# A change to a kernel

A Trainium2 kernel in raw Bass. Each change is traced through the code before it is run; then its result is given, and at the end why.

## The inputs

From the reference program:

~~~python
kernel_name = 'mk_sandwich_d1_jaxref_r8_5de0bf'
~~~

The reference program's inputs, by name, type and shape:

~~~text
L0_attn_x: float32 [4, 1024, 128]
L0_attn_ln_g: float32 [128]
L0_attn_ln_b: float32 [128]
L0_attn_wq: float32 [128, 1024]
L0_attn_bq: float32 [1024]
L0_attn_wk: float32 [128, 1024]
L0_attn_bk: float32 [1024]
L0_attn_wv: float32 [128, 1024]
L0_attn_bv: float32 [1024]
L0_attn_w0: float32 [1024, 128]
L0_attn_b0: float32 [128]
L0_ffn_router_w: float32 [8, 128]
L0_ffn_lora_down: float32 [8, 16, 128]
L0_ffn_lora_up: float32 [8, 128, 16]
~~~

## The kernel

This version passes the check below. Parts that the changes do not touch are left out, as marked.

~~~python
import concourse.bass as bass
from concourse import mybir
from contextlib import ExitStack
def sandwich_kernel(nc, x, ln_gb, w_pairs, qk_bias, bv, w0, b0, router_t, down_t, up_r, out, xnt_dram, sums_dram):
    fp32, fp32r, bf16 = mybir.dt.float32, mybir.dt.float32r, mybir.dt.bfloat16
    ALU = mybir.AluOpType
    ACT = mybir.ActivationFunctionType
    AX = mybir.AxisListType
    P = 128
    T, E = x.shape
    B = 4
    S = T // B
    QB = S // P
    HD = w0.shape[0]
    D = 64
    PAIRS = HD // P
    N = B * PAIRS
    STEPS = 2 * QB
    HALF = S // 2
    HB = QB // 2
    EXPERTS = router_t.shape[1]
    RANK = P // EXPERTS
    EPS = 1e-5
    SCALE = D ** -0.5
    MASKED = -1e30
    TURNS = [[(c, min(4, QB - k // 2 - c)) for c in range(0, QB - k // 2, 4)] for k in range(STEPS)]
    TURN0 = [sum(len(t) for t in TURNS[:k]) for k in range(STEPS)]
    NTURN = sum(len(t) for t in TURNS)
    EVACS = NTURN // 2
    EVACS0 = TURN0[STEPS // 2] // 2
    W_DMAS, STACK_DMAS = 4, 6
    A_LINKS, B_LINKS = 8, 21
    ctx = ExitStack()
    with ctx:
        def sb(name, shape, dt=fp32):
            return ctx.enter_context(nc.sbuf_tensor(name, shape, dt))
        def ps(name, shape, dt=fp32):
            return ctx.enter_context(nc.psum_tensor(name, shape, dt))
        def sem(name):
            return ctx.enter_context(nc.semaphore(name))
        ident = sb("ident", [P, P])
# ... lines 42 to 44 left out
        b0_row = sb("b0_row", [P, E])
# ... lines 46 to 52 left out
        wt = sb("wt", [P, 3, P])
        bias_col = sb("bias_col", [P, 2])
        bv_row = sb("bv_row", [P, P])
        w0_sb = sb("w0_sb", [P, E])
        xnt = sb("xnt", [P, S])
        q_raw = sb("q_raw", [P, S])
        k_raw = sb("k_raw", [P, S])
        q_low = sb("q_low", [P, S], fp32r)
        stacks = [sb(f"stacks{i}", [P, 6, S], fp32r) for i in range(2)]
        QA, QBS, KHA, KHB, KLA, KLB = range(6)
# ... lines 63 to 69 left out
        inv_sums = sb("inv_sums", [P, 2, QB])
# ... lines 71 to 77 left out
        x_a = sb("x_a", [P, QB, E])
        y_a = sb("y_a", [P, QB, E])
        z_a = sb("z_a", [P, QB, E])
        zt_a = sb("zt_a", [P, S])
        x_b = sb("x_b", [P, QB, E])
        res_b = sb("res_b", [P, QB, E])
        u_b = sb("u_b", [P, QB, E])
        u_t = sb("u_t", [P, S])
        dg_t = sb("dg_t", [P, S])
        stats = [sb(f"stats{i}", [P, QB, 6]) for i in range(5)]
        moments = [sb(f"moments{i}", [P, 7, QB]) for i in range(5)]
        sc = [ps(f"sc{i}", [P, S]) for i in range(2)]
        tp = [ps(f"tp{i}", [P, 512]) for i in range(2)]
        po = ps("po", [P, HALF])
        pp = ps("pp", [P, 512])
        s_small, s_const = sem("s_small"), sem("s_const")
        s_xa, s_xb = sem("s_xa"), sem("s_xb")
        s_da, s_db = sem("s_da"), sem("s_db")
        s_va, s_vb = sem("s_va"), sem("s_vb")
        s_pa, s_pb = sem("s_pa"), sem("s_pb")
        s_ya = sem("s_ya")
        s_dt, s_vt, s_pt = sem("s_dt"), sem("s_vt"), sem("s_pt")
        s_z = sem("s_z")
        s_zt = sem("s_zt")
        s_xnt = sem("s_xnt")
        s_xnt_out = sem("s_xnt_out")
        s_y = sem("s_y")
        s_r = sem("s_r")
        s_x1 = sem("s_x1")
        s_u = sem("s_u")
# ... lines 108 to 125 left out
        s_qk = sem("s_qk")
        s_q_out = sem("s_q_out")
        s_k_out = sem("s_k_out")
        s_q_high = sem("s_q_high")
        s_k_high = sem("s_k_high")
        s_cut = sem("s_cut")
        s_q_cut = sem("s_q_cut")
        s_k_cut = sem("s_k_cut")
        s_stack = sem("s_stack")
        s_v = sem("s_v")
        s_v_out = sem("s_v_out")
# ... lines 137 to 167 left out
        def reach(eng, semaphore, count):
            if not (isinstance(count, int) and count == 0):
                eng.wait_ge(semaphore, count)
        @block.sync
        def _(sp):
            def load_x(dst, c, done):
                sp.dma_start(dst[:], x[bass.ds(c * S, S), :].rearrange("(t p) e -> p t e", p=P)).then_inc(done, 16)
            def load_weights(n, with_x=True):
                p, b, column = n % PAIRS, (n // PAIRS) * S, (n % PAIRS) * P
                sp.dma_start(wt[:].rearrange("p a c -> p (a c)"),
                             w_pairs[bass.ds(p, 1), :, :].rearrange("o p n -> (o p) n")).then_inc(s_w, 16)
                sp.dma_start(bias_col[:], qk_bias[bass.ds(p, 1), :, :].rearrange("o p n -> (o p) n")).then_inc(s_w, 16)
                sp.dma_start(bv_row[:], bv[0:1, bass.ds(column, P)].to_broadcast([P, P])).then_inc(s_w, 16)
                if with_x:
                    sp.dma_start(xnt[:], xnt_dram[:, bass.ds(b, S)]).then_inc(s_w, 16)
            def build_stacks(n, parity):
                st, q_lo = stacks[parity][:].bitcast(fp32), q_low[:].bitcast(fp32)
                sp.wait_ge(s_q_cut, n + 1)
                sp.dma_start(st[D:P, QA, :], q_lo[0:D, :]).then_inc(s_stack, 16)
                sp.dma_start(st[0:D, QBS, :], q_lo[D:P, :]).then_inc(s_stack, 16)
                sp.wait_ge(s_k_cut, n + 1)
                for k in (KHA, KLA):
                    sp.dma_start(st[D:P, k, :], st[0:D, k, :]).then_inc(s_stack, 16)
                for k in (KHB, KLB):
                    sp.dma_start(st[0:D, k, :], st[D:P, k, :]).then_inc(s_stack, 16)
            def spread_sums(g):
                sp.wait_ge(s_inv, g + 1)
                sp.dma_start(sums_dram.rearrange("h p i -> p h i"), inv_sums[:]).then_inc(s_inv_out, 16)
                sp.wait_ge(s_inv_out, 16 * (g + 1))
                for h in range(2):
# ... lines 198 to 200 left out
            def spread_half(half):
                sp.wait_ge(s_inv, N + half)
                dram = sums_dram[half:half + 1, :, :].rearrange("o p i -> (o p i)").rearrange("(h p i) -> h p i", h=2, p=P)
                sp.dma_start(dram.rearrange("h p i -> p h i"), inv_sums[:, :, half * HB:(half + 1) * HB]).then_inc(s_inv_out, 16)
                sp.wait_ge(s_inv_out, 16 * (N + half))
                for h in range(2):
# ... lines 207 to 226 left out
            def pair(g, parity, first, last, side):
                i, c, after, before = side or (None, 0, False, False)
                if i == 0 and after:
                    load_x(x_b, c - 1, s_xb)
                if i == 0 and before:
                    load_x(x_a, c + 1, s_xa)
                if not first:
                    spread_sums(g - 1)
                if not last:
                    build_stacks(g + 1, 1 - parity)
                    sp.wait_ge(s_v_out, 2 * g + 4)
                    sp.wait_ge(s_k_out, 2 * g + 4)
                    load_weights((g + 2) % N)
                if not first:
                    sp.wait_ge(s_acc, 2 * g)
                if i == 3 and before:
                    sp.wait_ge(s_xnt, 2 * c + 4)
                sp.dma_start(w0_sb[:], w0[bass.ds((g % PAIRS) * P, P), :]).then_inc(s_w0, 16)
                if i == 3 and before:
                    store_xnt(c + 1, zt_a)
                    sp.wait_ge(s_xnt_out, 16 * (c + 2))
                if i == 3 and after:
                    store_result(c - 1)
# ... lines 250 to 260 left out
        def _(pool):
# ... lines 262 to 276 left out
            nc.gpsimd.affine_select(out=own[:], in_=own[:], compare_op=ALU.is_ge, fill=0.0, base=0,
                                    pattern=[[-RANK, EXPERTS]], channel_multiplier=1).then_inc(s_const, 1)
            pool.wait_ge(s_const, 2)
            nc.gpsimd.affine_select(out=own[:], in_=own[:], compare_op=ALU.is_ge, fill=0.0, base=RANK - 1,
                                    pattern=[[RANK, EXPERTS]], channel_multiplier=-1).then_inc(s_const, 1)
            def inverse_roots(norm, c):
                made, done, count = (s_va, s_pa, c * 2 + 1 + norm) if norm < 2 else (s_vb, s_pb, c * 3 + norm - 1)
                pool.wait_ge(made, count)
                m = moments[norm]
                nc.gpsimd.tensor_tensor(m[:, 6, :], m[:, 5, :], minus_half[:], ALU.pow).then_inc(done, 1)
                pool.wait_ge(done, count)
            def inverse_roots_of(norm, part, count):
                pool.wait_ge(s_vt, count)
                m = moments[norm]
                nc.gpsimd.tensor_tensor(m[:, 6, part], m[:, 5, part], minus_half[:, part], ALU.pow).then_inc(s_pt, 1)
                pool.wait_ge(s_pt, count)
            def start_acc(c):
                pool.wait_ge(s_ya, c + 1)
                nc.gpsimd.tensor_tensor(acc[:, bass.ds(c * QB, QB), :], y_a[:],
                                        b0_row[:].unsqueeze(1).to_broadcast([P, QB, E]), ALU.add).then_inc(s_y, 1)
                pool.wait_ge(s_y, c + 1)
            def add_x(c):
                pool.wait_ge(s_xb, 16 * (c + 1))
                pool.wait_ge(s_r, c + 1)
                nc.gpsimd.tensor_tensor(x_b[:], x_b[:], res_b[:], ALU.add).then_inc(s_x1, 1)
                pool.wait_ge(s_x1, c + 1)
            inverse_roots(0, 0)
            inverse_roots(1, 0)
            start_acc(0)
            def low(dst, src, hi):
                return nc.gpsimd.tensor_tensor(dst, src, hi.bitcast(fp32), ALU.subtract)
            def cut_q(n, parity, first):
                st = stacks[parity]
                pool.wait_ge(s_q_high, n + 1)
                if not first:
                    if isinstance(n, int) and n == 1:
                        pool.wait_ge(s_k_cut, 1)
                    else:
                        pool.wait_ge(s_norm, 2 * n - 3)
                    pool.wait_ge(s_stack, 16 * STACK_DMAS * n)
                low(q_low[0:D, :], q_raw[0:D, :], st[0:D, QA, :]).then_inc(s_cut, 1)
                pool.wait_ge(s_cut, 2 * n + 1)
                low(q_low[D:P, :], q_raw[D:P, :], st[D:P, QBS, :]).then_inc(s_q_cut, 1)
            def cut_k(n, parity):
                st = stacks[parity]
                if isinstance(n, int) and n <= 1:
                    pool.wait_ge(s_q_cut, n + 1)
                else:
                    reach(pool, s_norm, 2 * (n - 1))
                pool.wait_ge(s_k_high, n + 1)
                low(st[0:D, KLA, :], k_raw[0:D, :], st[0:D, KHA, :]).then_inc(s_cut, 1)
                pool.wait_ge(s_cut, 2 * n + 2)
                low(st[D:P, KLB, :], k_raw[D:P, :], st[D:P, KHB, :]).then_inc(s_k_cut, 1)
            def normalise(g, half, before, count):
                apart = isinstance(g, int) and g == N - 1
                if apart:
                    inv = inv_row[:, half * HALF:(half + 1) * HALF].rearrange("p (q i) -> p i q", i=HB)
                else:
                    inv = inv_row[:].rearrange("p (q i) -> p i q", i=QB)[:, half * HB:(half + 1) * HB, :]
                pool.wait_ge(before, count)
                if half == 0 or apart:
                    pool.wait_ge(s_inv_row, 32 * (g + 1 + half * apart))
                reach(pool, s_w0p, 2 * g)
                pool.wait_ge(s_o_out, 2 * g + 1 + half)
                q = slice(half * HALF, (half + 1) * HALF)
                nc.gpsimd.tensor_tensor(o_norm[:, q].rearrange("p (i q) -> p i q", q=P),
                                        o_raw[:, q].rearrange("p (i q) -> p i q", q=P),
                                        inv, ALU.mult).then_inc(s_norm, 1)
            cut_q(0, 0, True)
            cut_k(0, 0)
            def pair(g, parity, first, last, side):
                i, c, after, before = side or (None, 0, False, False)
                if (i == 1 and after) or (i == 2 and before):
                    pool.wait_ge(s_k_cut, g + 1)
                    if i == 1:
                        add_x(c - 1)
                    else:
                        start_acc(c + 1)
                if not first:
                    normalise(g - 1, 0, s_k_cut, N if last else g + 1)
                if not last:
                    cut_q(g + 1, 1 - parity, False)
                if not first:
                    normalise(g - 1, 1, *((s_norm, 2 * g - 1) if last else (s_q_cut, g + 2)))
                if i == 3 and after:
                    pool.wait_ge(s_norm, 2 * g)
                    inverse_roots(4, c - 1)
                if not last:
                    cut_k(g + 1, 1 - parity)
                roots = {0: [(2, c - 1)] * after + [(0, c + 1)] * before, 1: [(3, c - 1)] * after,
                         2: [(1, c + 1)] * before}.get(i)
                if roots:
                    pool.wait_ge(s_k_cut, g + 2)
                    for root in roots:
                        inverse_roots(*root)
            pairs(pool, pair)
            normalise(N - 1, 0, s_norm, 2 * N - 2)
            h0, h1 = slice(0, HB), slice(HB, QB)
            pool.wait_ge(s_norm, 2 * N - 1)
            inverse_roots_of(2, h0, 1)
            normalise(N - 1, 1, s_norm, 2 * N - 1)
            pool.wait_ge(s_norm, 2 * N)
            for count, (norm, part) in enumerate(((3, h0), (2, h1), (3, h1), (4, h0), (4, h1))):
                inverse_roots_of(norm, part, count + 2)
        @block.tensor
        def _(pe):
            def turn_four(src, a, bank=pp):
                for j in range(4):
                    last = nc.tensor.transpose(bank[:, j * P:(j + 1) * P], src[:, 4 * a + j, :], ident[:])
                return last
            def turn_z(c, a):
                pe.wait_ge(s_z, c + 1)
                turn_four(z_a, a).then_inc(s_zt, 1)
                return s_xnt, c * 2 + a + 1
            def turn_u(c, a, bank=pp, later=0):
                pe.wait_ge(s_u, c + 1 + later)
                turn_four(u_b, a, bank).then_inc(s_ut, 1)
                return s_ut_out, c * 2 + a + 1
            def logits(c, bank=pp):
                pe.wait_ge(s_first, c + 1)
                nc.tensor.matmul(bank[:, 0:EXPERTS], first_tok[:], router_sb[:], start=True, stop=True).then_inc(s_logit, 1)
                return s_lcopy, c + 1
            def project_down(c, a, bank=pp):
                pe.wait_ge(s_ut_out, c * 2 + a + 1)
                nc.tensor.matmul(bank[:, 0:512], down_sb[:], u_t[:, a * 512:(a + 1) * 512], start=True,
                                 stop=True).then_inc(s_down, 1)
                return s_dg, c * 2 + a + 1
            def project_up(c, a, bank=pp):
                pe.wait_ge(s_dg, c * 2 + a + 1)
                pe.wait_ge(s_upg, c + 1)
# ... lines 407 to 411 left out
                return s_f, c * 2 + a + 1
            pe.wait_ge(s_const, 3)
            pe.wait_ge(s_small, 16 * 5)
            pe.wait_ge(*turn_z(0, 0))
            pe.wait_ge(*turn_z(0, 1))
            def project(n, part):
                if part == 0:
                    pe.wait_ge(s_w, 16 * W_DMAS * (n + 1) - 16)
                c = part % 2
                nc.tensor.matmul(pp[:], wt[:, part // 2, :], xnt[:, c * HALF:(c + 1) * HALF],
                                 start=True, stop=True).then_inc(s_qk, 1)
            def project_v(n, c):
                for j in range(4):
                    t = 4 * c + j
                    last = nc.tensor.matmul(pp[:, j * P:(j + 1) * P], xnt[:, t * P:(t + 1) * P], wt[:, 2, :],
                                            start=True, stop=True)
                last.then_inc(s_v, 1)
            def scores(g, parity, k):
# ... lines 430 to 452 left out
            def outputs(g, parity, half, blocks):
# ... lines 454 to 459 left out
                if j == half * HB:
                    last.then_inc((s_pv0, s_pv1)[half], 1)
            def project_out(g, c, bank=pp):
                pe.wait_ge(s_norm, 2 * g + 1 + c)
                if c == 0:
# ... lines 465 to 467 left out
                    last = nc.tensor.matmul(bank[:, j * P:(j + 1) * P], o_norm[:, t * P:(t + 1) * P], w0_sb[:],
                                            start=True, stop=True)
                last.then_inc(s_w0p, 1)
            project(0, 0)
            pe.wait_ge(s_q_out, 1)
            project(0, 1)
            pe.wait_ge(s_q_out, 2)
            project(0, 2)
            pe.wait_ge(s_k_out, 1)
            project(0, 3)
            pe.wait_ge(s_k_out, 2)
            project_v(0, 0)
            pe.wait_ge(s_v_out, 1)
            project_v(0, 1)
            AFTER = {1: {14: (turn_u, 0), 15: (turn_u, 1)},
                     2: {10: (logits,), 11: (project_down, 0), 12: (project_down, 1),
                         14: (project_up, 0), 15: (project_up, 1)}}
            BEFORE = {3: {12: (turn_z, 0), 13: (turn_z, 1)}}
            def pair(g, parity, first, last, side):
                n = g + 1
                i, c, after, before = side or (None, 0, False, False)
                busy = []
                def pp_after(semaphore, count):
                    reach(pe, semaphore, count)
                for k in range(STEPS):
                    if k == 0:
                        pe.wait_ge(s_stack, 16 * STACK_DMAS * (g + 1))
                    if k > 1 or not first:
                        pe.wait_ge(s_exp, STEPS * g + k - 1)
# ... lines 497 to 568 left out
            project_up(b, 1, tp[0])
        @block.scalar
        def _(act):
            act.wait_ge(s_small, 16 * 5)
            def take_z(c, a, dst):
                act.wait_ge(s_zt, c * 2 + a + 1)
                nc.scalar.activation(dst[:, a * 512:(a + 1) * 512], pp[:], ACT.Identity,
                                     bias=ln_col[:, 1:2], scale=ln_col[:, 0:1]).then_inc(s_xnt, 1)
            def take_u(c, a, bank=pp):
                act.wait_ge(s_ut, c * 2 + a + 1)
                nc.scalar.copy(u_t[:, a * 512:(a + 1) * 512], bank[:, 0:512]).then_inc(s_ut_out, 1)
            def spread_first(c):
                act.wait_ge(s_ut_out, c * 2 + 1)
                nc.scalar.copy(first_tok[:], u_t[:, 0:1].to_broadcast([P, P])).then_inc(s_first, 1)
            def exp_logits(c):
                act.wait_ge(s_lm, c + 1)
                nc.scalar.activation(gate[:, 2, :], gate[:, 0, :], ACT.Exp, bias=gate[:, 1, 0:1]).then_inc(s_ge, 1)
            def take_down(c, a, bank=pp):
                act.wait_ge(s_down, c * 2 + a + 1)
                nc.scalar.copy(dg_t[:, a * 512:(a + 1) * 512], bank[:, 0:512]).then_inc(s_dg, 1)
            def gate_up(c):
                act.wait_ge(s_gate, c + 1)
                nc.scalar.activation(up_gated[:], up_sb[:], ACT.Copy, scale=gate[:, 7, 0:1]).then_inc(s_upg, 1)
            take_z(0, 0, xnt)
            take_z(0, 1, xnt)
            def take_k(n, c, wait):
                act.wait_ge(s_qk, 4 * n + 3 + c)
                if wait:
                    act.wait_ge(s_k_cut, n)
                nc.scalar.activation(k_raw[:, c * HALF:(c + 1) * HALF], pp[:], ACT.Identity,
                                     bias=bias_col[:, 1:2]).then_inc(s_k_out, 1)
            def take_o(g, half):
                act.wait_ge((s_pv0, s_pv1)[half], g + 1)
                if not (isinstance(g, int) and g == 0):
                    act.wait_ge(s_norm, 2 * (g - 1) + 1 + half)
                nc.scalar.copy(o_raw[:, half * HALF:(half + 1) * HALF], po[:]).then_inc(s_o_out, 1)
            def take_turn(g, k):
                i, h = k // 2, k % 2
                for n, (c0, m) in enumerate(TURNS[k]):
                    t = TURN0[k] + n
                    if t % 2:
                        continue
                    reach(act, s_pv0 if i < HB else s_pv1, g)
                    act.wait_ge(s_turn, NTURN * g + t + 1)
                    dst, at = (turned0, 0) if i < HB else (turned1, HB)
                    nc.scalar.copy(dst[:, h, i + c0 - at:i + c0 - at + m, (i - at) * P:(i - at + 1) * P],
                                   tp[0][:, 0:m * P].rearrange("p (j q) -> p j q", q=P)).then_inc(s_ta, 1)
            act.wait_ge(s_w, 16 * W_DMAS - 16)
            take_k(0, 0, False)
            take_k(0, 1, False)
            AFTER = {1: {14: lambda b: (take_u(b, 0), spread_first(b)), 15: lambda b: take_u(b, 1)},
                     2: {11: lambda b: (exp_logits(b), take_down(b, 0)), 12: lambda b: take_down(b, 1), 13: gate_up}}
            BEFORE = {3: {12: lambda b: take_z(b, 0, zt_a), 13: lambda b: take_z(b, 1, zt_a)}}
            def pair(g, parity, first, last, side):
                stage, c, after, before = side or (None, 0, False, False)
                for k in range(STEPS):
                    i, h = k // 2, k % 2
                    width = (QB - i) * P
                    if k == 3 and not last:
                        take_k(g + 1, 0, True)
                    if k == 5 and not last:
                        take_k(g + 1, 1, True)
                    act.wait_ge(s_max, STEPS * g + k + 1)
                    if k == 0 and not first:
                        act.wait_ge(s_inv, g)
                    nc.scalar.activation(probs[k % 2][:, 0:width], sc[k % 2][:, 0:width], ACT.Exp,
                                         bias=neg_max[:, k:k + 1],
                                         accum_out=sums[parity][:, h, i:i + 1]).then_inc(s_exp, 1)
                    if k == 6 and not first:
                        take_o(g - 1, 1)
                    if k == (12 if last else 15):
                        take_o(g, 0)
                    if k:
                        take_turn(g, k - 1)
                    elif not first:
                        take_turn(g - 1, STEPS - 1)
                    for wanted, table, b in ((after, AFTER, c - 1), (before, BEFORE, c + 1)):
                        if wanted and k in table.get(stage, {}):
                            table[stage][k](b)
# ... lines 648 to 659 left out
        def _(dve):
            links = {s_da: 0, s_db: 0, s_dt: 0}
            def link(ins, semaphore, c):
                if semaphore is s_dt:
                    links[s_dt] += 1
                    ins.then_inc(s_dt, 1)
                    return dve.wait_ge(s_dt, links[s_dt])
                per_batch = A_LINKS if semaphore is s_da else B_LINKS
                links[semaphore] = links[semaphore] % per_batch + 1
                ins.then_inc(semaphore, 1)
                dve.wait_ge(semaphore, c * per_batch + links[semaphore])
            def chain_of(norm):
                return s_da if norm < 2 else s_db
            def norm_stats(norm, src, c, blocks):
                for t in blocks:
                    last = nc.vector.bn_stats(stats[norm][:, t, :], src[:, t, :])
                if QB - 1 in blocks:
                    link(last, chain_of(norm), c)
            def norm_moments(norm, c, part=slice(0, QB), by=None):
                m, by = moments[norm], by or chain_of(norm)
                me, qe, mo, qo = (stats[norm][:, part, a:a + 1].rearrange("p t o -> p (t o)") for a in (1, 2, 4, 5))
                nc.vector.tensor_tensor(m[:, 0, part], me, mo, ALU.add)
                nc.vector.tensor_tensor(m[:, 1, part], me, mo, ALU.subtract)
                link(nc.vector.tensor_tensor(m[:, 2, part], qe, qo, ALU.add), by, c)
                nc.vector.tensor_scalar(m[:, 3, part], m[:, 0, part], 0.5, None, ALU.mult)
                link(nc.vector.tensor_tensor(m[:, 4, part], m[:, 1, part], m[:, 1, part], ALU.mult), by, c)
                link(nc.vector.scalar_tensor_tensor(out=m[:, 4, part], in0=m[:, 4, part], scalar=E / 4,
                                                    in1=m[:, 2, part], op0=ALU.mult, op1=ALU.add), by, c)
                nc.vector.tensor_scalar(m[:, 5, part], m[:, 4, part], 1.0 / E, EPS, ALU.mult,
                                        ALU.add).then_inc(s_vt if by is s_dt else s_va if norm < 2 else s_vb, 1)
            def norm_apply(norm, dst, src, c, blocks, done):
                if 0 in blocks:
                    dve.wait_ge(*((s_pa, c * 2 + 1 + norm) if norm < 2 else (s_pb, c * 3 + norm - 1)))
                m = moments[norm]
                for t in blocks:
                    last = nc.vector.tensor_scalar(dst[:, t, :], src[:, t, :], m[:, 3, t:t + 1], m[:, 6, t:t + 1],
                                                   ALU.subtract, ALU.mult)
                if QB - 1 in blocks:
                    last.then_inc(done, 1)
            def acc_of(c):
                return acc[:, bass.ds(c * QB, QB), :]
            def a1_stats(c, blocks):
                if 0 in blocks:
                    dve.wait_ge(s_xa, 16 * (c + 1))
                norm_stats(0, x_a, c, blocks)
            def a2_stats(c, blocks):
# ... lines 706 to 746 left out
            def take_up(c, a, bank=pp):
                dve.wait_ge(s_up, c * 2 + a + 1)
                f = u_b[:, 4 * a:4 * a + 4, :]
                nc.vector.tensor_tensor(f, bank[:].rearrange("p (j e) -> p j e", e=E), f, ALU.add).then_inc(s_f, 1)
            def spread(use, counts):
                assert sum(counts.values()) == QB
                table, t = {}, 0
                for k, m in counts.items():
                    table[k] = [lambda b, blocks=range(t, t + m): use(b, blocks)]
                    t += m
                return table
            def at(k, use):
                return {k: [use]}
            def stage_of(*tables):
                return {k: [use for t in tables for use in t.get(k, [])] for k in range(STEPS)}
            B1, B2, B3 = (lambda b: norm_moments(2, b)), (lambda b: norm_moments(3, b)), (lambda b: norm_moments(4, b))
            AFTER = {0: stage_of(spread(lambda b, t: norm_stats(2, acc_of(b), b, t), {k: 1 for k in range(8)}), at(9, B1),
# ... lines 764 to 771 left out
            BEFORE = {0: stage_of(spread(a1_stats, {9: 3, 10: 3, 11: 2}), at(13, lambda b: norm_moments(0, b))),
                      1: stage_of(spread(lambda b, t: norm_apply(0, y_a, x_a, b, t, s_ya), {14: 4, 15: 4})),
                      2: stage_of(spread(a2_stats, {k: 1 for k in range(8)}), at(8, lambda b: norm_moments(1, b))),
                      3: stage_of(spread(lambda b, t: norm_apply(1, z_a, y_a, b, t, s_z), {7: 2, 8: 2, 9: 2, 10: 2}))}
            def in_turn(tables, c):
                for table in tables:
                    for step in sorted(table):
                        for use in table[step]:
                            use(c)
            dve.wait_ge(s_small, 16 * 5)
            dve.wait_ge(s_const, 3)
            in_turn([BEFORE[i] for i in range(4)], 0)
            def take_q(n, c, wait):
                dve.wait_ge(s_qk, 4 * n + 1 + c)
                if wait:
                    dve.wait_ge(s_q_cut, n)
                nc.vector.tensor_scalar(q_raw[:, c * HALF:(c + 1) * HALF], pp[:], bias_col[:, 0:1], SCALE,
                                        ALU.add, ALU.mult).then_inc(s_q_out, 1)
            def high(n, parity, raw, a, b, out, done, c):
                dve.wait_ge(out, 2 * n + 1 + c)
                q = slice(c * HALF, (c + 1) * HALF)
                nc.vector.tensor_copy(stacks[parity][0:D, a, q], raw[0:D, q])
                last = nc.vector.tensor_copy(stacks[parity][D:P, b, q], raw[D:P, q])
                if c:
                    last.then_inc(done, 1)
            def high_q(n, parity, c):
                high(n, parity, q_raw, QA, QBS, s_q_out, s_q_high, c)
            def high_k(n, parity, c):
                high(n, parity, k_raw, KHA, KHB, s_k_out, s_k_high, c)
            def take_v(n, parity, c, wait):
                dve.wait_ge(s_v, 2 * n + 1 + c)
                if wait:
                    reach(dve, s_pv1, n - 1)
                nc.vector.tensor_tensor(v_sb[parity][:, 4 * c:4 * c + 4, :],
                                        pp[:].rearrange("p (j d) -> p j d", d=P),
                                        bv_row[:].unsqueeze(1).to_broadcast([P, 4, P]), ALU.add).then_inc(s_v_out, 1)
            def take_turn(g, k):
                i, h = k // 2, k % 2
                for n, (c0, m) in enumerate(TURNS[k]):
# ... lines 811 to 816 left out
                    nc.vector.tensor_copy(dst[:, h, i + c0 - at:i + c0 - at + m, (i - at) * P:(i - at + 1) * P],
                                          tp[1][:, 0:m * P].rearrange("p (j q) -> p j q", q=P)).then_inc(s_td, 1)
            def invert_sums(g, parity):
                dve.wait_ge(s_exp, STEPS * (g + 1))
# ... lines 821 to 823 left out
            def invert_half(half):
                dve.wait_ge(s_exp, STEPS * (N - 1) + (half + 1) * (STEPS // 2))
                dve.wait_ge(s_inv_out, 16 * (N - 1 + half))
                dve.wait_ge(s_norm, 2 * N - 2)
                part = slice(half * HB, (half + 1) * HB)
                nc.vector.reciprocal(inv_sums[:, :, part], sums[(N - 1) % 2][:, :, part]).then_inc(s_inv, 1)
            def add_out(g, c, bank=pp):
                dve.wait_ge(s_w0p, 2 * g + 1 + c)
                reach(dve, s_acc, 2 * g)
                a = acc[:].rearrange("p t e -> p (t e)")[:, bass.ds((g // PAIRS) * (QB * E) + c * 512, 512)]
                nc.vector.tensor_tensor(a, bank[:], a, ALU.add).then_inc(s_acc, 1)
            dve.wait_ge(s_w, 16 * W_DMAS - 16)
            take_q(0, 0, False)
            take_q(0, 1, False)
            for c in range(2):
                high_q(0, 0, c)
            for c in range(2):
                high_k(0, 0, c)
            take_v(0, 0, 0, False)
            take_v(0, 0, 1, False)
            def pair(g, parity, first, last, side):
                stage, c, after, before = side or (None, 0, False, False)
                for k in range(STEPS):
                    i, h = k // 2, k % 2
                    width = (QB - i) * P
                    dve.wait_ge(s_score, STEPS * g + k + 1)
                    nc.vector.tensor_reduce(neg_max[:, k:k + 1], sc[k % 2][:, 0:width], AX.X, ALU.max,
                                            negate=True).then_inc(s_max, 1)
                    if k == 0 and not first:
                        invert_sums(g - 1, 1 - parity)
                        take_turn(g - 1, STEPS - 1)
                    if k in (0, 2) and not last:
                        take_q(g + 1, k // 2, True)
                    if k == 4 and not first:
                        add_out(g - 1, 0)
                    if k in (7, 8) and not last:
                        take_v(g + 1, 1 - parity, k - 7, not first)
                    if k == 9 and not first:
                        add_out(g - 1, 1)
                    if k == 9 and last:
                        invert_half(0)
                    if k:
                        take_turn(g, k - 1)
                    if k in (1, 3) and not last:
                        high_q(g + 1, 1 - parity, k // 2)
                    if k in (5, 6) and not last:
                        high_k(g + 1, 1 - parity, k - 5)
                    for wanted, table, b in ((after, AFTER, c - 1), (before, BEFORE, c + 1)):
                        if wanted and k in table.get(stage, {}):
                            for use in table[stage][k]:
                                use(b)
            pairs(dve, pair)
            take_turn(N - 1, STEPS - 1)
            invert_half(1)
            add_out(N - 1, 0)
            b = B - 1
            def stats_of(norm, src, half):
                for t in range(half * HB, (half + 1) * HB):
                    last = nc.vector.bn_stats(stats[norm][:, t, :], src[:, t, :])
                link(last, s_dt, b)
                norm_moments(norm, b, slice(half * HB, (half + 1) * HB), s_dt)
            def apply_to(norm, dst, src, half, count):
                dve.wait_ge(s_pt, count)
                m = moments[norm]
                for t in range(half * HB, (half + 1) * HB):
                    last = nc.vector.tensor_scalar(dst[:, t, :], src[:, t, :], m[:, 3, t:t + 1], m[:, 6, t:t + 1],
                                                   ALU.subtract, ALU.mult)
                return last
            def add_half(dst, one, other, half):
                part = slice(half * HB, (half + 1) * HB)
                return nc.vector.tensor_tensor(dst[:, part, :], one[:, part, :], other[:, part, :], ALU.add)
            def first_norms(half, count):
                link(apply_to(2, res_b, acc_of(b), half, count), s_dt, b)
                link(add_half(x_b, x_b, res_b, half), s_dt, b)
                stats_of(3, x_b, half)
            dve.wait_ge(s_acc, 2 * N - 1)
            stats_of(2, acc_of(b), 0)
            dve.wait_ge(s_xb, 16 * B)
            first_norms(0, 1)
            add_out(N - 1, 1, tp[0])
            dve.wait_ge(s_acc, 2 * N)
            stats_of(2, acc_of(b), 1)
            apply_to(3, u_b, x_b, 0, 2).then_inc(s_u, 1)
            first_norms(1, 3)
            take_logits(b, tp[1])
            rank_logits(b)
            make_gate(b)
            apply_to(3, u_b, x_b, 1, 4).then_inc(s_u, 1)
            for half in range(2):
                take_up(b, half, (pp, tp[0])[half])
                dve.wait_ge(s_f, 2 * b + half + 1)
                stats_of(4, u_b, half)
            for half in range(2):
                link(apply_to(4, res_b, u_b, half, 5 + half), s_dt, b)
                add_half(res_b, res_b, x_b, half).then_inc(s_res, 1)
def kernel(**inputs):
    import numpy as np
# ... lines 921 to 945 left out
    args = {n: nc.dram_tensor(n, v.shape, mb.dt.from_np(v.dtype), kind="ExternalInput").ap() for n, v in arrays.items()}
    out = nc.dram_tensor("out", arrays["x"].shape, f32, kind="ExternalOutput").ap()
    xnt = nc.dram_tensor("xnt_dram", (128, arrays["x"].shape[0]), f32).ap()
    sums = nc.dram_tensor("sums_dram", (2, 128, 8), f32).ap()
# ... lines 950 to 953 left out
~~~

## The check

Each version is built for the chip and then run in the instruction-level simulator with its race detector on. The run must end, and the outputs must be finite and agree with the reference within bounds. A version can fail by a data race, a semaphore race, a deadlock, NaN or inf, wrong values, a read of memory that it has not written, or a refusal by the build. The simulator fills memory that was never written with NaN and refuses most reads of bytes that still belong to an earlier tile.

## Change 1, to the kernel above

~~~diff
--- before.py
+++ after.py
@@ -97,6 +97,7 @@
         s_pa, s_pb = sem("s_pa"), sem("s_pb")
         s_ya = sem("s_ya")
         s_dt, s_vt, s_pt = sem("s_dt"), sem("s_vt"), sem("s_pt")
+        s_z0 = sem("s_z0")
         s_z = sem("s_z")
         s_zt = sem("s_zt")
         s_xnt = sem("s_xnt")
@@ -185,11 +186,10 @@
                 sp.wait_ge(s_q_cut, n + 1)
                 sp.dma_start(st[D:P, QA, :], q_lo[0:D, :]).then_inc(s_stack, 16)
                 sp.dma_start(st[0:D, QBS, :], q_lo[D:P, :]).then_inc(s_stack, 16)
-                sp.wait_ge(s_k_cut, n + 1)
-                for k in (KHA, KLA):
-                    sp.dma_start(st[D:P, k, :], st[0:D, k, :]).then_inc(s_stack, 16)
-                for k in (KHB, KLB):
-                    sp.dma_start(st[0:D, k, :], st[D:P, k, :]).then_inc(s_stack, 16)
+                for a, b, done in ((KHA, KHB, s_k_high), (KLA, KLB, s_k_cut)):
+                    sp.wait_ge(done, n + 1)
+                    sp.dma_start(st[D:P, a, :], st[0:D, a, :]).then_inc(s_stack, 16)
+                    sp.dma_start(st[0:D, b, :], st[D:P, b, :]).then_inc(s_stack, 16)
             def spread_sums(g):
                 sp.wait_ge(s_inv, g + 1)
                 sp.dma_start(sums_dram.rearrange("h p i -> p h i"), inv_sums[:]).then_inc(s_inv_out, 16)
@@ -280,7 +280,7 @@
             nc.gpsimd.affine_select(out=own[:], in_=own[:], compare_op=ALU.is_ge, fill=0.0, base=RANK - 1,
                                     pattern=[[RANK, EXPERTS]], channel_multiplier=-1).then_inc(s_const, 1)
             def inverse_roots(norm, c):
-                made, done, count = (s_va, s_pa, c * 2 + 1 + norm) if norm < 2 else (s_vb, s_pb, c * 3 + norm - 1)
+                made, done, count = (s_va, s_pa, (c - 1) * 2 + 1 + norm) if norm < 2 else (s_vb, s_pb, c * 3 + norm - 1)
                 pool.wait_ge(made, count)
                 m = moments[norm]
                 nc.gpsimd.tensor_tensor(m[:, 6, :], m[:, 5, :], minus_half[:], ALU.pow).then_inc(done, 1)
@@ -300,8 +300,10 @@
                 pool.wait_ge(s_r, c + 1)
                 nc.gpsimd.tensor_tensor(x_b[:], x_b[:], res_b[:], ALU.add).then_inc(s_x1, 1)
                 pool.wait_ge(s_x1, c + 1)
-            inverse_roots(0, 0)
-            inverse_roots(1, 0)
+            h0, h1 = slice(0, HB), slice(HB, QB)
+            for count, (norm, part) in enumerate(((0, h0), (0, h1), (1, h0), (1, h1))):
+                inverse_roots_of(norm, part, count + 1)
+            pool.wait_ge(s_small, 16 * 5)
             start_acc(0)
             def low(dst, src, hi):
                 return nc.gpsimd.tensor_tensor(dst, src, hi.bitcast(fp32), ALU.subtract)
@@ -319,8 +321,10 @@
                 low(q_low[D:P, :], q_raw[D:P, :], st[D:P, QBS, :]).then_inc(s_q_cut, 1)
             def cut_k(n, parity):
                 st = stacks[parity]
-                if isinstance(n, int) and n <= 1:
-                    pool.wait_ge(s_q_cut, n + 1)
+                if isinstance(n, int) and n == 0:
+                    pool.wait_ge(s_y, 1)
+                elif isinstance(n, int) and n == 1:
+                    pool.wait_ge(s_q_cut, 2)
                 else:
                     reach(pool, s_norm, 2 * (n - 1))
                 pool.wait_ge(s_k_high, n + 1)
@@ -342,7 +346,6 @@
                 nc.gpsimd.tensor_tensor(o_norm[:, q].rearrange("p (i q) -> p i q", q=P),
                                         o_raw[:, q].rearrange("p (i q) -> p i q", q=P),
                                         inv, ALU.mult).then_inc(s_norm, 1)
-            cut_q(0, 0, True)
             cut_k(0, 0)
             def pair(g, parity, first, last, side):
                 i, c, after, before = side or (None, 0, False, False)
@@ -371,22 +374,21 @@
                         inverse_roots(*root)
             pairs(pool, pair)
             normalise(N - 1, 0, s_norm, 2 * N - 2)
-            h0, h1 = slice(0, HB), slice(HB, QB)
             pool.wait_ge(s_norm, 2 * N - 1)
-            inverse_roots_of(2, h0, 1)
+            inverse_roots_of(2, h0, 5)
             normalise(N - 1, 1, s_norm, 2 * N - 1)
             pool.wait_ge(s_norm, 2 * N)
             for count, (norm, part) in enumerate(((3, h0), (2, h1), (3, h1), (4, h0), (4, h1))):
-                inverse_roots_of(norm, part, count + 2)
+                inverse_roots_of(norm, part, count + 6)
         @block.tensor
         def _(pe):
             def turn_four(src, a, bank=pp):
                 for j in range(4):
                     last = nc.tensor.transpose(bank[:, j * P:(j + 1) * P], src[:, 4 * a + j, :], ident[:])
                 return last
-            def turn_z(c, a):
-                pe.wait_ge(s_z, c + 1)
-                turn_four(z_a, a).then_inc(s_zt, 1)
+            def turn_z(c, a, bank=pp, done=None):
+                pe.wait_ge(done or s_z, c + 1)
+                turn_four(z_a, a, bank).then_inc(s_zt, 1)
                 return s_xnt, c * 2 + a + 1
             def turn_u(c, a, bank=pp, later=0):
                 pe.wait_ge(s_u, c + 1 + later)
@@ -412,18 +414,18 @@
                 return s_f, c * 2 + a + 1
             pe.wait_ge(s_const, 3)
             pe.wait_ge(s_small, 16 * 5)
-            pe.wait_ge(*turn_z(0, 0))
-            pe.wait_ge(*turn_z(0, 1))
-            def project(n, part):
+            turn_z(0, 0, tp[0], s_z0)
+            turn_z(0, 1, tp[1])
+            def project(n, part, bank=pp):
                 if part == 0:
                     pe.wait_ge(s_w, 16 * W_DMAS * (n + 1) - 16)
                 c = part % 2
-                nc.tensor.matmul(pp[:], wt[:, part // 2, :], xnt[:, c * HALF:(c + 1) * HALF],
+                nc.tensor.matmul(bank[:, 0:512], wt[:, part // 2, :], xnt[:, c * HALF:(c + 1) * HALF],
                                  start=True, stop=True).then_inc(s_qk, 1)
-            def project_v(n, c):
+            def project_v(n, c, bank=pp):
                 for j in range(4):
                     t = 4 * c + j
-                    last = nc.tensor.matmul(pp[:, j * P:(j + 1) * P], xnt[:, t * P:(t + 1) * P], wt[:, 2, :],
+                    last = nc.tensor.matmul(bank[:, j * P:(j + 1) * P], xnt[:, t * P:(t + 1) * P], wt[:, 2, :],
                                             start=True, stop=True)
                 last.then_inc(s_v, 1)
             def scores(g, parity, k):
@@ -468,17 +470,14 @@
                     last = nc.tensor.matmul(bank[:, j * P:(j + 1) * P], o_norm[:, t * P:(t + 1) * P], w0_sb[:],
                                             start=True, stop=True)
                 last.then_inc(s_w0p, 1)
-            project(0, 0)
-            pe.wait_ge(s_q_out, 1)
-            project(0, 1)
-            pe.wait_ge(s_q_out, 2)
-            project(0, 2)
-            pe.wait_ge(s_k_out, 1)
-            project(0, 3)
-            pe.wait_ge(s_k_out, 2)
-            project_v(0, 0)
-            pe.wait_ge(s_v_out, 1)
-            project_v(0, 1)
+            pe.wait_ge(s_xnt, 1)
+            project(0, 0, pp)
+            project(0, 2, po)
+            pe.wait_ge(s_xnt, 2)
+            project(0, 1, tp[0])
+            project(0, 3, tp[1])
+            project_v(0, 0, sc[1][:, 0:512])
+            project_v(0, 1, sc[1][:, 512:1024])
             AFTER = {1: {14: (turn_u, 0), 15: (turn_u, 1)},
                      2: {10: (logits,), 11: (project_down, 0), 12: (project_down, 1),
                          14: (project_up, 0), 15: (project_up, 1)}}
@@ -569,10 +568,12 @@
             project_up(b, 1, tp[0])
         @block.scalar
         def _(act):
+            act.wait_ge(s_const, 3)
+            nc.scalar.activation(inv_sums[:, 0, 0:1], ident[:, 0:1], ACT.Exp)
             act.wait_ge(s_small, 16 * 5)
-            def take_z(c, a, dst):
+            def take_z(c, a, dst, bank=pp):
                 act.wait_ge(s_zt, c * 2 + a + 1)
-                nc.scalar.activation(dst[:, a * 512:(a + 1) * 512], pp[:], ACT.Identity,
+                nc.scalar.activation(dst[:, a * 512:(a + 1) * 512], bank[:], ACT.Identity,
                                      bias=ln_col[:, 1:2], scale=ln_col[:, 0:1]).then_inc(s_xnt, 1)
             def take_u(c, a, bank=pp):
                 act.wait_ge(s_ut, c * 2 + a + 1)
@@ -589,13 +590,13 @@
             def gate_up(c):
                 act.wait_ge(s_gate, c + 1)
                 nc.scalar.activation(up_gated[:], up_sb[:], ACT.Copy, scale=gate[:, 7, 0:1]).then_inc(s_upg, 1)
-            take_z(0, 0, xnt)
-            take_z(0, 1, xnt)
-            def take_k(n, c, wait):
-                act.wait_ge(s_qk, 4 * n + 3 + c)
+            take_z(0, 0, xnt, tp[0])
+            take_z(0, 1, xnt, tp[1])
+            def take_k(n, c, wait, bank=pp):
+                act.wait_ge(s_qk, 4 * n + (3 + c if wait else 2 + 2 * c))
                 if wait:
                     act.wait_ge(s_k_cut, n)
-                nc.scalar.activation(k_raw[:, c * HALF:(c + 1) * HALF], pp[:], ACT.Identity,
+                nc.scalar.activation(k_raw[:, c * HALF:(c + 1) * HALF], bank[:], ACT.Identity,
                                      bias=bias_col[:, 1:2]).then_inc(s_k_out, 1)
             def take_o(g, half):
                 act.wait_ge((s_pv0, s_pv1)[half], g + 1)
@@ -614,8 +615,8 @@
                     nc.scalar.copy(dst[:, h, i + c0 - at:i + c0 - at + m, (i - at) * P:(i - at + 1) * P],
                                    tp[0][:, 0:m * P].rearrange("p (j q) -> p j q", q=P)).then_inc(s_ta, 1)
             act.wait_ge(s_w, 16 * W_DMAS - 16)
-            take_k(0, 0, False)
-            take_k(0, 1, False)
+            take_k(0, 0, False, po)
+            take_k(0, 1, False, tp[1])
             AFTER = {1: {14: lambda b: (take_u(b, 0), spread_first(b)), 15: lambda b: take_u(b, 1)},
                      2: {11: lambda b: (exp_logits(b), take_down(b, 0)), 12: lambda b: take_down(b, 1), 13: gate_up}}
             BEFORE = {3: {12: lambda b: take_z(b, 0, zt_a), 13: lambda b: take_z(b, 1, zt_a)}}
@@ -667,7 +668,8 @@
                 per_batch = A_LINKS if semaphore is s_da else B_LINKS
                 links[semaphore] = links[semaphore] % per_batch + 1
                 ins.then_inc(semaphore, 1)
-                dve.wait_ge(semaphore, c * per_batch + links[semaphore])
+                before = (c - 1 if semaphore is s_da else c) * per_batch
+                dve.wait_ge(semaphore, before + links[semaphore])
             def chain_of(norm):
                 return s_da if norm < 2 else s_db
             def norm_stats(norm, src, c, blocks):
@@ -689,7 +691,7 @@
                                         ALU.add).then_inc(s_vt if by is s_dt else s_va if norm < 2 else s_vb, 1)
             def norm_apply(norm, dst, src, c, blocks, done):
                 if 0 in blocks:
-                    dve.wait_ge(*((s_pa, c * 2 + 1 + norm) if norm < 2 else (s_pb, c * 3 + norm - 1)))
+                    dve.wait_ge(*((s_pa, (c - 1) * 2 + 1 + norm) if norm < 2 else (s_pb, c * 3 + norm - 1)))
                 m = moments[norm]
                 for t in blocks:
                     last = nc.vector.tensor_scalar(dst[:, t, :], src[:, t, :], m[:, 3, t:t + 1], m[:, 6, t:t + 1],
@@ -773,19 +775,35 @@
                       1: stage_of(spread(lambda b, t: norm_apply(0, y_a, x_a, b, t, s_ya), {14: 4, 15: 4})),
                       2: stage_of(spread(a2_stats, {k: 1 for k in range(8)}), at(8, lambda b: norm_moments(1, b))),
                       3: stage_of(spread(lambda b, t: norm_apply(1, z_a, y_a, b, t, s_z), {7: 2, 8: 2, 9: 2, 10: 2}))}
-            def in_turn(tables, c):
-                for table in tables:
-                    for step in sorted(table):
-                        for use in table[step]:
-                            use(c)
-            dve.wait_ge(s_small, 16 * 5)
+            def stats_of(norm, src, half):
+                for t in range(half * HB, (half + 1) * HB):
+                    last = nc.vector.bn_stats(stats[norm][:, t, :], src[:, t, :])
+                link(last, s_dt, 0)
+                norm_moments(norm, 0, slice(half * HB, (half + 1) * HB), s_dt)
+            def apply_to(norm, dst, src, half, count):
+                dve.wait_ge(s_pt, count)
+                m = moments[norm]
+                for t in range(half * HB, (half + 1) * HB):
+                    last = nc.vector.tensor_scalar(dst[:, t, :], src[:, t, :], m[:, 3, t:t + 1], m[:, 6, t:t + 1],
+                                                   ALU.subtract, ALU.mult)
+                return last
             dve.wait_ge(s_const, 3)
-            in_turn([BEFORE[i] for i in range(4)], 0)
-            def take_q(n, c, wait):
-                dve.wait_ge(s_qk, 4 * n + 1 + c)
+            dve.wait_ge(s_xa, 16)
+            stats_of(0, x_a, 0)
+            stats_of(0, x_a, 1)
+            link(apply_to(0, y_a, x_a, 0, 1), s_dt, 0)
+            stats_of(1, y_a, 0)
+            last = apply_to(0, y_a, x_a, 1, 2)
+            last.then_inc(s_ya, 1)
+            dve.wait_ge(s_ya, 1)
+            stats_of(1, y_a, 1)
+            apply_to(1, z_a, y_a, 0, 3).then_inc(s_z0, 1)
+            apply_to(1, z_a, y_a, 1, 4).then_inc(s_z, 1)
+            def take_q(n, c, wait, bank=pp):
+                dve.wait_ge(s_qk, 4 * n + (1 + c if wait else 1 + 2 * c))
                 if wait:
                     dve.wait_ge(s_q_cut, n)
-                nc.vector.tensor_scalar(q_raw[:, c * HALF:(c + 1) * HALF], pp[:], bias_col[:, 0:1], SCALE,
+                nc.vector.tensor_scalar(q_raw[:, c * HALF:(c + 1) * HALF], bank[:], bias_col[:, 0:1], SCALE,
                                         ALU.add, ALU.mult).then_inc(s_q_out, 1)
             def high(n, parity, raw, a, b, out, done, c):
                 dve.wait_ge(out, 2 * n + 1 + c)
@@ -798,12 +816,12 @@
                 high(n, parity, q_raw, QA, QBS, s_q_out, s_q_high, c)
             def high_k(n, parity, c):
                 high(n, parity, k_raw, KHA, KHB, s_k_out, s_k_high, c)
-            def take_v(n, parity, c, wait):
+            def take_v(n, parity, c, wait, bank):
                 dve.wait_ge(s_v, 2 * n + 1 + c)
                 if wait:
                     reach(dve, s_pv1, n - 1)
                 nc.vector.tensor_tensor(v_sb[parity][:, 4 * c:4 * c + 4, :],
-                                        pp[:].rearrange("p (j d) -> p j d", d=P),
+                                        bank.rearrange("p (j d) -> p j d", d=P),
                                         bv_row[:].unsqueeze(1).to_broadcast([P, 4, P]), ALU.add).then_inc(s_v_out, 1)
             def take_turn(g, k):
                 i, h = k // 2, k % 2
@@ -834,13 +852,18 @@
                 nc.vector.tensor_tensor(a, bank[:], a, ALU.add).then_inc(s_acc, 1)
             dve.wait_ge(s_w, 16 * W_DMAS - 16)
             take_q(0, 0, False)
-            take_q(0, 1, False)
+            take_q(0, 1, False, tp[0])
             for c in range(2):
                 high_q(0, 0, c)
             for c in range(2):
                 high_k(0, 0, c)
-            take_v(0, 0, 0, False)
-            take_v(0, 0, 1, False)
+            dve.wait_ge(s_q_high, 1)
+            nc.vector.tensor_tensor(q_low[0:D, :], q_raw[0:D, :], stacks[0][0:D, QA, :].bitcast(fp32),
+                                    ALU.subtract).then_inc(s_cut, 1)
+            nc.vector.tensor_tensor(q_low[D:P, :], q_raw[D:P, :], stacks[0][D:P, QBS, :].bitcast(fp32),
+                                    ALU.subtract).then_inc(s_q_cut, 1)
+            for c in range(2):
+                take_v(0, 0, c, False, sc[1][:, c * 512:(c + 1) * 512])
             def pair(g, parity, first, last, side):
                 stage, c, after, before = side or (None, 0, False, False)
                 for k in range(STEPS):
@@ -857,7 +880,7 @@
                     if k == 4 and not first:
                         add_out(g - 1, 0)
                     if k in (7, 8) and not last:
-                        take_v(g + 1, 1 - parity, k - 7, not first)
+                        take_v(g + 1, 1 - parity, k - 7, not first, pp[:])
                     if k == 9 and not first:
                         add_out(g - 1, 1)
                     if k == 9 and last:
@@ -877,18 +900,6 @@
             invert_half(1)
             add_out(N - 1, 0)
             b = B - 1
-            def stats_of(norm, src, half):
-                for t in range(half * HB, (half + 1) * HB):
-                    last = nc.vector.bn_stats(stats[norm][:, t, :], src[:, t, :])
-                link(last, s_dt, b)
-                norm_moments(norm, b, slice(half * HB, (half + 1) * HB), s_dt)
-            def apply_to(norm, dst, src, half, count):
-                dve.wait_ge(s_pt, count)
-                m = moments[norm]
-                for t in range(half * HB, (half + 1) * HB):
-                    last = nc.vector.tensor_scalar(dst[:, t, :], src[:, t, :], m[:, 3, t:t + 1], m[:, 6, t:t + 1],
-                                                   ALU.subtract, ALU.mult)
-                return last
             def add_half(dst, one, other, half):
                 part = slice(half * HB, (half + 1) * HB)
                 return nc.vector.tensor_tensor(dst[:, part, :], one[:, part, :], other[:, part, :], ALU.add)
@@ -899,22 +910,22 @@
             dve.wait_ge(s_acc, 2 * N - 1)
             stats_of(2, acc_of(b), 0)
             dve.wait_ge(s_xb, 16 * B)
-            first_norms(0, 1)
+            first_norms(0, 5)
             add_out(N - 1, 1, tp[0])
             dve.wait_ge(s_acc, 2 * N)
             stats_of(2, acc_of(b), 1)
-            apply_to(3, u_b, x_b, 0, 2).then_inc(s_u, 1)
-            first_norms(1, 3)
+            apply_to(3, u_b, x_b, 0, 6).then_inc(s_u, 1)
+            first_norms(1, 7)
             take_logits(b, tp[1])
             rank_logits(b)
             make_gate(b)
-            apply_to(3, u_b, x_b, 1, 4).then_inc(s_u, 1)
+            apply_to(3, u_b, x_b, 1, 8).then_inc(s_u, 1)
             for half in range(2):
                 take_up(b, half, (pp, tp[0])[half])
                 dve.wait_ge(s_f, 2 * b + half + 1)
                 stats_of(4, u_b, half)
             for half in range(2):
-                link(apply_to(4, res_b, u_b, half, 5 + half), s_dt, b)
+                link(apply_to(4, res_b, u_b, half, 9 + half), s_dt, b)
                 add_half(res_b, res_b, x_b, half).then_inc(s_res, 1)
 def kernel(**inputs):
     import numpy as np
~~~

### Trace

1. Hunks in order.
 - New semaphore `s_z0`.
 - `build_stacks`: KHA/KHB copies wait `s_k_high`, KLA/KLB wait `s_k_cut`; still six increments of `s_stack`.
 - Pool `inverse_roots`: `s_va`/`s_pa` counts shift down by one batch; the prologue uses `inverse_roots_of` by halves on `s_vt`/`s_pt`; a `s_small` wait is added before `start_acc(0)`.
 - `cut_k` waits at n = 0 and 1; Pool's `cut_q(0, ...)` is removed; tail counts are +4.
 - PE: `turn_z` to `tp[0]`, `tp[1]`; first projections to `pp`, `po`, `tp[0]`, `tp[1]`, `sc[1]`; the waits on `s_q_out`, `s_k_out` and `s_v_out` between them go.
 - ACT: a dummy Exp into `inv_sums`; `take_z` and `take_k` get banks, and `take_k` new counts.
 - DVE: `link` and `norm_apply` bases shift; the prologue runs by halves; the `s_small` wait goes; `take_q` and `take_v` get banks; q_low of pair 0 is made here; tail counts are +4.

2. Prologue counts. Do the half roots match? DVE's `norm_moments(..., s_dt)` raises `s_vt` in the order (0,h0)=1, (0,h1)=2, (1,h0)=3, (1,h1)=4. Pool runs that same list with counts 1 to 4. DVE applies use 1, 2, 3, 4. The second half of y_a raises `s_ya`, then `dve.wait_ge(s_ya, 1)` precedes `stats_of(1, y_a, 1)`; the first half was linked on `s_dt`. Pool touches columns h0 of a moments tile while DVE writes h1: disjoint elements. No disagreement.

3. Tail counts. `s_vt` order there: (2,h0)=5, (3,h0)=6, (2,h1)=7, (3,h1)=8, (4,h0)=9, (4,h1)=10. Pool: 5, then `count + 6` for count 0..4 gives 6..10 in the list order (3,h0),(2,h1),(3,h1),(4,h0),(4,h1). DVE waits 5, 6, 7, 8, 9, 10 in matching places. `links[s_dt]` simply keeps growing across prologue and tail, so its waits stay exact.

4. Batch chains. The first loop use is batch 1: `(c - 1) * 2 + 1 + norm` gives 1 and 2, and nothing raised `s_va` or `s_pa` before. For `s_da`, each norm makes 1 + 3 links, 8 per batch = `A_LINKS`; base (1-1)*8 = 0, so waits run 1..8; batch 3 has base 16. `s_db` keeps base `c * per_batch`. `s_z`, `s_ya` and `s_y` still get one increment for batch 0, so their c + 1 counts hold.

5. Removed `s_small` waits. Could DVE read a constant early? The prologue reads only x_a, y_a, stats and moments, after `dve.wait_ge(s_xa, 16)`. Later DVE reads follow `dve.wait_ge(s_qk, ...)`, whose producer PE stands behind `pe.wait_ge(s_small, 16 * 5)`. Pool's b0_row read is covered by its new `s_small` wait. `minus_half` belongs to left-out set-up lines; Pool's first root waits on `s_vt`, which follows DVE's `s_const` 3.

6. First projections. PE order raises `s_qk` as (0,0)=1, (0,2)=2, (0,1)=3, (0,3)=4. `take_q` waits 1 + 2c = 1, 3; `take_k` waits 2 + 2c = 2, 4. Banks agree: q in `pp`, `tp[0]`; k in `po`, `tp[1]`. Overwriting `tp[0]` and `tp[1]` needs `take_z` finished reading: `pe.wait_ge(s_xnt, 2)` precedes both. The xnt half for (0,0) and (0,2) is guarded by `s_xnt` 1. `turn_z(0, 0)` needs z_a blocks 0..3, which `s_z0` follows; `turn_z(0, 1)` needs blocks 4..7, which `s_z` follows. Each output is 512 fp32, one 2 KiB bank, and project_v's two halves of `sc[1]` are separate banks, so DVE reads one while PE writes the other.

7. Reuse of those banks by pair 0. Scores at k = 0 wait `s_stack` 96, which needs `s_q_cut` and `s_k_cut`. On DVE the q cut follows both `take_q` and the `high_k` waits on `s_k_out` 2. So `pp`, `po`, `tp[0]` and `tp[1]` have been read before PE passes k = 0.

8. `sc[1]` is different: is `take_v(0, ...)` done before scores k = 1 overwrite it? `take_v` follows the increment of `s_q_cut` on DVE, so `s_stack` does not cover it, and `if k > 1 or not first` skips the `s_exp` wait at k = 1 of the first pair. The lines after it, and `scores`, are left out.

   Printed evidence: DVE at k = 0 runs `take_q(g + 1, 0, True)` from `pp`, before the reduce of k = 1. In the passing version `pp` was last read by `take_v(0, 0, 1)`, so PE's project(1, 0) had to wait on `s_v_out` reaching 2, through `pp_after`. If that projection is issued in PE's k = 0 trip, as the consumer's place suggests, that unchanged wait precedes scores k = 1. This rests on a left-out line and remains the open point; the printed lines show no race.

9. DVE q cut. `dve.wait_ge(s_q_high, 1)` follows the last high copy, the earlier copies having gone through the same FIFO. Operands pair at partition 0 or at 64, so the two SBUF inputs start in one quadrant, as the Trainium skill's VectorE page asks. q_low is read by SP after `s_q_cut`; the lower half is the earlier VectorE instruction, and the PSUM page calls that queue strict FIFO. Pool's next q_low write waits `s_stack` 96.

10. `s_cut` now has two incrementers. Pool's `wait_ge(s_cut, 2)` in `cut_k(0)` needs DVE's one and Pool's own one, since no third increment can come before that wait. So it cannot be met by the wrong pair. `cut_q(1)` then waits 3, `cut_k(1)` waits 4, as before. `s_q_cut` gets DVE's 1, then Pool's 2 only after `s_stack` 96.

11. Early KHA/KHB copies. The DMA writes st[D:P, KHA] and st[0:D, KHB]. The cut reads st[0:D, KHA] and st[D:P, KHB]: only reads overlap. Old readers were scores of pair n - 2; `high_k` sits on DVE behind a reduce of pair n - 1, hence behind all those scores. `s_stack` is waited on only at full multiples of 96.

12. Weights reload of xnt, wt, bias_col. PE's project_v is last in its prologue, and DVE's `take_v` follows `high_k`, which waits `s_k_out` 2; so `s_v_out` 2 implies every first reader on PE, ACT and DVE is done. The SP prologue is left out, but any wait that covered `s_v_out` still covers them.

13. Dummy Exp. ident is ready at `s_const` 3, as PE relies on too. Its write into `inv_sums` has no semaphore, but DVE's first reciprocal waits `s_exp` 16, raised by later ScalarE instructions of the strict FIFO. The value is exp(0) or exp(1), finite, then overwritten.

14. Deadlock? PE waits `s_z0`, then `s_z`; DVE needs only `s_xa`, `s_const` and Pool's roots; Pool's roots need only `s_vt`. ACT and PE then alternate through `s_zt` and `s_xnt`. DVE's cut needs nothing of Pool. No cycle.

15. Forecast: counts, banks and orders close. The riskiest new access is `take_v` reading `sc[1]` against scores k = 1; what should close it is the `s_v_out` wait that project(1, 0) on `pp` already needed. A data race there is the main alternative. A pass is expected.

Verdict before the run: it passes the check (chance of passing: 75 in 100).

### Result

The version passed the check.

## Why change 1 passed

A near version failed with a data race:

~~~text
RaceCondition: Single-core race (core 0)
READ(b0_row) without proper synchronization with prior op WRITE(b0_row) that updates s_small to 80, but this READ only waited on s_small >= 0. The prior op is SDMA packets on HWDGE queue of SP (qSPDynamicHW) engines 0,1,2,3,4,5,6,7,8,9,10,11,12,13,14,15 (#5 on engine 0).
Prior Instruction I-57 :  SP DMACopy out=[dt.float32@b0_row_set:[[128, 128], [1, 128]]] in=[dt.float32@b0_set:[[0, 128], [1, 128]]] queue=qSPDynamicHW mode=Copy oob_is_err=True cce_op=AluOpType.bypass single_packet=False ant_dge_precooked=True  update:S[s_small]+=16
[cut]
~~~

From that version to this one:

~~~diff
--- before.py
+++ after.py
@@ -304,4 +304,5 @@
             for count, (norm, part) in enumerate(((0, h0), (0, h1), (1, h0), (1, h1))):
                 inverse_roots_of(norm, part, count + 1)
+            pool.wait_ge(s_small, 16 * 5)
             start_acc(0)
             def low(dst, src, hi):
~~~

The place that could most easily break is Pool's `start_acc(0)`, which reads `b0_row`, a tile filled by an SP DMA. Before the change Pool needed no `s_small` wait there. DVE ran `dve.wait_ge(s_small, 16 * 5)` before its prologue, and Pool's roots waited on `s_va`, which that DVE work raised, so the DMA was ordered through DVE.

The change drops the DVE wait. DVE's prologue now starts from `s_const` and `s_xa` only, so Pool's waits on `s_vt`, `s_pt` and `s_ya` show that `x_a` arrived and say nothing of `b0_row`. The added `pool.wait_ge(s_small, 16 * 5)` restores the order.

The near version differs only by that line. Its message names `READ(b0_row)` against I-57, the DMA that "updates s_small to 80", with the read having "only waited on s_small >= 0". The message, cut as shown, prints no reader instruction; it is likely the add in `start_acc(0)`, the printed Pool use of the tile.

The rule comes from the message and the Trainium skill's page on DMA: a reader is ordered after a DMA through that DMA's full completion count, waited on directly or through another engine's wait. Here the first DMA on `s_xa`, issued before the one of `b0_row` on `s_small`, orders nothing about it. Behaviour on a chip was not run.

The trace in hindsight. The forecast was right. Step 5 decided it: it listed the reads that lost the removed DVE wait and closed `b0_row` with Pool's new line. It did not spell out that Pool had been covered through `s_va`, and the last step named `sc[1]` as the riskiest access instead.



Step 8 rested on the left-out lines of `pair` and `scores`, and step 12 on the left-out SP prologue. The pass settles both for the simulator only. Step 9 leaned on strict FIFO to cover the first half of `q_low`, which raises `s_cut` and not `s_q_cut`; the checker accepted it, and the chip was not run.

To carry over. When a change removes a DMA wait from one engine, list every other engine that was ordered after that DMA only through this engine's increments, and find for each the wait that now covers its first read of the loaded tile.
